# A change to a kernel

A Trainium2 kernel in raw Bass. Each change is traced through the code before it is run; then its result is given, and at the end why.

## The inputs

From the reference program:

~~~python
kernel_name = 'mk_macaron_d1_jaxref_r8_8325b7'
~~~

The reference program's inputs, by name, type and shape:

~~~text
L0_attn_x: float32 [32, 256, 128]
L0_attn_A_log: float32 [128, 16]
L0_attn_B_param: float32 [128, 16]
L0_attn_C_param: float32 [128, 16]
L0_attn_log_dt: float32 [128]
L0_attn_in_w: float32 [256, 128]
L0_attn_in_b: float32 [256]
L0_attn_out_w: float32 [128, 128]
L0_attn_out_b: float32 [128]
L0_attn_ln_g: float32 [128]
L0_attn_ln_b: float32 [128]
L0_ffn_gamma_x: float32 [128]
L0_ffn_gamma_slot: float32 [128]
L0_ffn_slot_embeds: float32 [8, 64, 128]
L0_ffn_w1: float32 [128, 512]
L0_ffn_w2: float32 [512, 128]
~~~

## The kernel

This version passes the check below. Parts that the changes do not touch are left out, as marked.

~~~python
import math
from contextlib import ExitStack
import concourse.bass as bass
from concourse import mybir
F32 = mybir.dt.float32
F32R = mybir.dt.float32r
F16 = mybir.dt.float16
BF16 = mybir.dt.bfloat16
ALU = mybir.AluOpType
ACT = mybir.ActivationFunctionType
AX = mybir.AxisListType.X
P = 128
LN_EPS = 1e-5
RMS_EPS = 1e-12
LOG_A_MIN = math.log(1e-8)
DT_MIN, DT_MAX = 1e-4, 1.0
CLIP = 10.0
HALF = 4096.0
WIDE = 32768.0
def macaron_kernel(nc, x_in, A_log, B_param, C_param, log_dt, in_w, in_b, out_w, out_b,
                   ln_g, ln_b, gamma_x, gamma_slot, slot_embeds, w1, w2, out):
    NB, SEQ, D = x_in.shape
    TT = SEQ // P
    NT = NB * TT
    NS = A_log.shape[1]
    SLOTS = slot_embeds.shape[0] * slot_embeds.shape[1]
    ST = SLOTS // P
    HID = w1.shape[1]
    HT = HID // P
    assert D == P and TT == 2 and ST == 4 and HT == 4 and NB % 2 == 0
    CH = 8
    NCH = D // CH
    RING = 6
    LAG0 = SEQ // 2 - 1
    KP = 384
    XCH = 8
    XB = NB // XCH
    x_dram = x_in.rearrange("b (h p) d -> p (b h) d", p=P)
    out_dram = out.rearrange("b (h p) d -> p (b h) d", p=P)
    resp_dram = nc.dram_tensor("resp_dram", [D, 2, KP], F16, kind="Internal")
    ctx = ExitStack()
    with ctx:
        def sb(name, shape, dt=F32, where=ctx):
            return where.enter_context(nc.sbuf_tensor(name, shape, dt))
        def psum(name, shape):
            return ctx.enter_context(nc.psum_tensor(name, shape, F32))
        def sem(name):
            return ctx.enter_context(nc.semaphore(name))
        x = sb("x", [P, NT, D])
        ident = sb("ident", [P, P])
        identb = sb("identb", [P, P], BF16)
        flip = sb("flip", [P, P])
# ... lines 53 to 55 left out
        seh = sb("seh", [P, SLOTS], F32R)
# ... lines 57 to 71 left out
        rstd = sb("rstd", [P, NT])
        mhalf = sb("mhalf", [P, ST])
        bn6 = sb("bn6", [P, 2, 6])
        bnm = sb("bnm", [P, 2, 6])
# ... lines 76 to 79 left out
        mT = sb("mT", [P, 2 * SEQ])
        upd = sb("upd", [P, TT, D])
        sig = sb("sig", [P, TT, D])
        rsig = sb("rsig", [P, TT, D])
        xn = sb("xn", [P, 2, TT, D + 1], F32)
        xTh = sb("xTh", [P, 2, SEQ], F32R)
        xTl = sb("xTl", [P, 2, SEQ], F32R)
        E_c = sb("E_c", [P, TT, SLOTS], F32)
        E_d = sb("E_d", [P, TT, SLOTS], F32)
        E_cTh = sb("E_cTh", [P, 2, ST, SEQ], F16)
        E_cTl = sb("E_cTl", [P, 2, ST, SEQ], F16)
        slots_n = sb("slots_n", [P, ST, D], F32)
        sTh = sb("sTh", [P, SLOTS], F32R)
        sTl = sb("sTl", [P, SLOTS], F32R)
        hT = sb("hT", [P, HT, SLOTS], F32)
        proch = sb("proch", [P, ST, D], F16)
        procl = sb("procl", [P, ST, D], F16)
        cscale = sb("cscale", [P, 1])
        colmax = sb("colmax", [P, ST], F32)
        ncolmax = sb("ncolmax", [P, ST], BF16)
        rowmax = sb("rowmax", [P, TT], F32)
        nrowmax = sb("nrowmax", [P, TT], F32)
        rowsum = sb("rowsum", [P, 2, TT], F32)
        rrow = sb("rrow", [P, TT], F32)
# ... lines 104 to 106 left out
        raw_w1 = sb("raw_w1", [P, HID], F32, setup)
        raw_se = sb("raw_se", [P, ST, D], F32, setup)
        raw_in = sb("raw_in", [P, 2, D], F32, setup)
        raw_out = sb("raw_out", [P, D], F32, setup)
# ... lines 111 to 129 left out
        bscale = sb("bscale", [P, 1], F32, setup)
        sq = sb("sq", [P, ST, D], F32, setup)
        ss = sb("ss", [P, ST], F32, setup)
        ms = sb("ms", [P, ST], F32, setup)
        sef = sb("sef", [P, ST], F32, setup)
        se_n = sb("se_n", [P, ST, D], F32, setup)
        w1g = sb("w1g", [P, HID], F32, setup)
        lags = sb("lags", [P, SEQ], F32, setup)
# ... lines 138 to 159 left out
        toep = sb("toep", [P, RING, CH, 2, SEQ], F16)
        res, resb, yg, updc = xc, xm, mT[:, SEQ:].rearrange("p (h d) -> p h d", h=TT), sig
        bankL = psum("bankL", [P, TT, SLOTS])
        bankT = psum("bankT", [P, 2, 512])
        bankH = psum("bankH", [P, 2, 512])
        bankM = psum("bankM", [P, 2, 512])
        LT = bankT[:, :, :].rearrange("p a (s t) -> p (a s) t", t=SEQ)
        SC = 130
# ... lines 168 to 174 left out
        seT_ps, se_s, w1h_s, w1_s = (sem(n) for n in ("seT_ps", "se_s", "w1h_s", "w1_s"))
        wsum_s, bound_ps, b2_s, rb_s, w2_s = (sem(n) for n in ("wsum_s", "bound_ps", "b2_s", "rb_s", "w2_s"))
        bias_s, ones_s, rstd_s, EcTh_s, proch_s = (sem(n) for n in ("bias_s", "ones_s", "rstd_s", "EcTh_s", "proch_s"))
# ... lines 178 to 183 left out
        mbn_s, mag_s, mvar_s = (sem(n) for n in ("mbn_s", "mag_s", "mvar_s"))
        xn_s, xT_ps, xTh_s, xT_s = (sem(n) for n in ("xn_s", "xT_ps", "xTh_s", "xT_s"))
        LT_ps, L_ps, Ld_ps = (sem(n) for n in ("LT_ps", "L_ps", "Ld_ps"))
        cmax_s, ncmax_s, rmax_s, nrmax_s = (sem(n) for n in ("cmax_s", "ncmax_s", "rmax_s", "nrmax_s"))
        Ec_s, Ed_s, EcT_ps, EcT_s = (sem(n) for n in ("Ec_s", "Ed_s", "EcT_ps", "EcT_s"))
        rrow_s, hrrow_s = sem("rrow_s"), sem("hrrow_s")
        slots_ps, rslot_s, slots_s = (sem(n) for n in ("slots_ps", "rslot_s", "slots_s"))
        sT_ps, sTh_s, sT_s = (sem(n) for n in ("sT_ps", "sTh_s", "sT_s"))
        h_ps, gelu_s, proc_ps, proc_s = (sem(n) for n in ("h_ps", "gelu_s", "proc_ps", "proc_s"))
        out_ps, x_s = sem("out_ps"), sem("x_s")
        mscale_s, xc_s, xm_s, mT_ps, mT_s = (sem(n) for n in ("mscale_s", "xc_s", "xm_s", "mT_ps", "mT_s"))
        uz_ps, e_s, zc_s, uh_s, u_s = (sem(n) for n in ("uz_ps", "e_s", "zc_s", "uh_s", "u_s"))
        e1_s, sig_s, z_s = (sem(n) for n in ("e1_s", "sig_s", "z_s"))
        conv_ps, y_s = sem("conv_ps"), sem("y_s")
        yg_s, ygT_ps, ygT_s, o_ps = (sem(n) for n in ("yg_s", "ygT_ps", "ygT_s", "o_ps"))
        rc_s, res_s, resb_s, upd_s, updc_s, mixed = (sem(n) for n in ("rc_s", "res_s", "resb_s", "upd_s", "updc_s", "mixed"))
        stored = sem("stored")
        block = ctx.enter_context(nc.Block())
        def steps(eng, body, first, loop_from, loop_to, last):
            for i in range(first, loop_from):
                body(i, i % 2, lambda k, i=i: 0 <= i + k < NB)
            with eng.Fori(0, (loop_to - loop_from) // 2, 1) as j:
                for p in range(2):
                    body(j * 2 + (loop_from + p), (loop_from + p) % 2, lambda k: True)
            for i in range(loop_to, last + 1):
                body(i, i % 2, lambda k, i=i: 0 <= i + k < NB)
        def h_bank(k):
            return (bankH[:, 0, :], bankH[:, 1, :], bankM[:, 0, :], bankH[:, 0, :])[k]
        def i_is(i, n):
            return type(i) is int and i == n
        def tile(t, n=1):
            return x[:, bass.ds(t, n), :]
        FFN1 = dict(first=-3, loop_from=3, loop_to=NB - 3, last=NB + 2)
        FFN2 = dict(first=-4, loop_from=2, loop_to=NB - 4, last=NB - 1)
        CONV_ROUNDS = NCH // RING
        def split3(eng, out_ap, ah, al, bh, bl, stop=True, start=True):
            eng.matmul(out_ap, ah, bh, start=start, stop=False)
            eng.matmul(out_ap, ah, bl, start=False, stop=False)
            return eng.matmul(out_ap, al, bh, start=False, stop=stop)
        def toeplitz(s, c, part, lag):
            return toep[:, s, c, part, lag:lag + P]
        def u_part(part, b):
            v = u[:, :, part, :].rearrange("p c (h b) -> p h c b", h=2)
            return v[:, :, :, bass.ds(b, 1)].rearrange("p h c o -> p h (c o)")
        u32 = u[:, :, :, :].rearrange("p c s n -> p (c s n)").bitcast(F32).rearrange("p (c n) -> p c n", n=2 * NB)
        def y_of(c, n):
            return u32[:, bass.ds(c, n), :]
        def conv_bank(s):
            b = (bankH, bankM, bankL)[s // 2]
            return b[:, s % 2, :].rearrange("p (c n) -> p c n", n=2 * NB)
        def conv_rounds(eng, chunk):
            with eng.Fori(0, CONV_ROUNDS, 1) as j:
                for s in range(RING):
                    chunk(j * RING + s, s, j)
            for s in range(NCH - CONV_ROUNDS * RING):
                chunk(CONV_ROUNDS * RING + s, s, CONV_ROUNDS)
# ... lines 240 to 278 left out
        def _(pool):
            pool.memset(ident[:, :], 0.0).then_inc(consts, 1)
            pool.memset(identb[:, :], 0.0).then_inc(consts, 1)
            pool.memset(flip[:, :], 0.0).then_inc(consts, 1)
            pool.wait_ge(consts, 3)
            for m in (ident, identb):
                pool.affine_select(out=m[:, :], in_=m[:, :], compare_op=ALU.not_equal, fill=1.0, base=0,
                                   pattern=[[-1, P]], channel_multiplier=1).then_inc(consts, 1)
# ... lines 287 to 295 left out
            def link(ins):
                count[0] += 1
                ins.then_inc(pool_seq, 1)
                pool.wait_ge(pool_seq, count[0])
            pool.wait_ge(se_floor, 1)
            pool.tensor_tensor(sef[:, :], ms[:, :], mhalf[:, :], ALU.pow).then_inc(se_scale, 1)
            pool.wait_ge(ssm_exp, 2)
            link(pool.tensor_scalar(dt[:, :], expdt[:, :], DT_MIN, DT_MAX, ALU.max, ALU.min))
            link(pool.tensor_scalar(logA[:, :], expA[:, :], dt[:, 0:1], -1.0, ALU.mult, ALU.mult))
            pool.tensor_scalar(logA[:, :], logA[:, :], LOG_A_MIN, 0.0, ALU.max, ALU.min).then_inc(logA_s, 1)
            def gains():
                link(pool.tensor_tensor(cb[:, :], Bp[:, :], Cp[:, :], ALU.mult))
# ... lines 308 to 311 left out
                while n:
                    link(pool.tensor_tensor(cbn[:, 0:n], cbn[:, 0:n], cbn[:, n:2 * n], ALU.add))
                    n //= 2
                link(pool.tensor_scalar(cbs[:, :], cbn[:, 0:1], 1e-18, 1.01 / HALF, ALU.max, ALU.mult))
                link(pool.tensor_tensor(rcbs[:, :], cbs[:, :], mone[:, :], ALU.pow))
                pool.tensor_scalar(cb[:, :], cb[:, :], rcbs[:, 0:1], None, ALU.mult).then_inc(cbs_s, 1)
                pool.wait_ge(cbs_s, 1)
            def response(q):
                n = NS // 2
                pool.wait_ge(powers_s, (q + 1) * n)
                mine = powers[:, q * n:(q + 1) * n, :]
                link(pool.tensor_tensor(mine, mine, cb[:, q * n:(q + 1) * n].unsqueeze(2).to_broadcast([P, n, SEQ]),
                                        ALU.mult))
                while n > 1:
                    n //= 2
                    link(pool.tensor_tensor(mine[:, 0:n, :], mine[:, 0:n, :], mine[:, n:2 * n, :], ALU.add))
                if q == 1:
                    link(pool.tensor_tensor(resp[:, :], powers[:, 0, :], powers[:, NS // 2, :], ALU.add))
            def response_parts():
                pool.memset(respp[:, :, 0:LAG0], 0.0).then_inc(resp_s, 1)
                pool.memset(respp[:, :, LAG0 + SEQ:KP], 0.0).then_inc(resp_s, 1)
                pool.tensor_copy(respp[:, 0, LAG0:LAG0 + SEQ], resp[:, :]).then_inc(resp_s, 1)
                pool.wait_ge(resp_s, 3)
                pool.tensor_tensor(respp[:, 1, LAG0:LAG0 + SEQ], resp[:, :], respp[:, 0, LAG0:LAG0 + SEQ],
                                   ALU.subtract).then_inc(resp_s, 1)
            def centred(dst, b, done, value):
                t = b * TT
                pool.tensor_tensor(dst, tile(t, TT), nmean[:, bass.ds(t, TT)].unsqueeze(2).to_broadcast([P, TT, D]),
                                   ALU.add).then_inc(done, 1)
                pool.wait_ge(done, value)
            def ffn_scale(base, i, par, has):
                if has(3):
                    pool.wait_ge(var_s, i + (base + 4))
                    pool.tensor_tensor(scale_x[:, 1 - par, :], floor_var[:, 1 - par, :], mhalf[:, 0:TT], ALU.pow)\
                        .then_inc(scale_s, 1)
# ... lines 347 to 374 left out
            def residual(i, has):
                c = i + 4
                if has(3):
                    pool.wait_ge(upd_s, c)
                centred(res[:, :, :], c, rc_s, i + 5)
                pool.tensor_tensor(res2[:, :, :], res[:, :, :],
                                   rstd[:, bass.ds(c * TT, TT)].unsqueeze(2).to_broadcast([P, TT, D]),
                                   ALU.mult).then_inc(res_s, 1)
                pool.wait_ge(res_s, i + 5)
                pool.tensor_tensor(resb[:, :, :], res2[:, :, :], obias[:, :].unsqueeze(1).to_broadcast([P, TT, D]),
                                   ALU.add).then_inc(resb_s, 1)
            def body2(i, par, has):
                if i_is(i, -4):
# ... lines 388 to 390 left out
                if has(4):
# ... lines 392 to 394 left out
                    pool.tensor_tensor(yg[:, :, :], y.rearrange("p h c o -> p h (c o)"),
                                       z[:, :, bass.ds(i + 4, 1), :].rearrange("p h o c -> p h (o c)"),
                                       ALU.mult).then_inc(yg_s, 1)
                    if not i_is(i, -4):
                        residual(i, has)
                ffn_scale(NB, i, par, has)
# ... lines 401 to 405 left out
        def _(act):
# ... lines 407 to 409 left out
            act.wait_ge(w_se, 16)
            for s in range(ST):
                e = act.activation(sq[:, s, :], raw_se[:, s, :], ACT.Square, accum_out=ss[:, s:s + 1])
            e.then_inc(se_sum, 1)
# ... lines 414 to 426 left out
            def second_half(base, i):
                act.wait_ge(sT_ps, i + (base + 1))
                act.activation(sTh[:, :], bankM[:, 0, :], ACT.Copy).then_inc(sTh_s, 1)
                for k in range(HT):
                    act.wait_ge(h_ps, i * HT + (base * HT + k + 1))
                    act.activation(hT[:, k, :], h_bank(k), ACT.Gelu).then_inc(gelu_s, 1)
            def combine_weights(base, i, nxt):
                act.wait_ge(nrmax_s, i + (base + 2))
                for t in range(TT):
                    act.activation(E_c[:, t, :], bankL[:, t, :], ACT.Exp, bias=nrowmax[:, t:t + 1],
                                   accum_out=rowsum[:, nxt, t:t + 1]).then_inc(Ec_s, 1)
            def parts(base, i, nxt, has):
                if has(0):
                    act.wait_ge(proc_ps, i + (base + 1))
                    act.activation(proch[:, :, :].rearrange("p s d -> p (s d)"), bankH[:, 1, :], ACT.Copy)\
                       .then_inc(proch_s, 1)
                if has(1):
                    act.wait_ge(Ld_ps, i + (base + 2))
                    act.activation(E_d[:, :, :], bankL[:, :, :], ACT.Exp).then_inc(Ed_s, 1)
                    act.wait_ge(EcT_ps, i + (base + 2))
                    act.activation(E_cTh[:, nxt, :, :], LT, ACT.Copy, scale=HALF).then_inc(EcTh_s, 1)
            def body1(i, par, has):
# ... lines 449 to 456 left out
                if has(-2):
                    uz = bankM[:, 0, :].rearrange("p (h r c) -> p h r c", h=2, r=2)
                    act.wait_ge(uz_ps, i - 1)
                    act.activation(u_part(0, i - 2), uz[:, :, 0, :], ACT.Copy).then_inc(uh_s, 1)
# ... lines 461 to 465 left out
            def body2(i, par, has):
                if has(0):
                    second_half(NB, i)
                if has(1):
                    combine_weights(NB, i, 1 - par)
                if has(4):
                    act.wait_ge(ygT_ps, i + 5)
                    act.activation(mT[:, 0:SEQ], bankH[:, 0, 0:SEQ], ACT.Copy).then_inc(ygT_s, 1)
                parts(NB, i, 1 - par, has)
            steps(act, body1, **FFN1)
            act.sem_inc(y_s, RING)
            def take_y(c, s, j):
                act.wait_ge(conv_ps, c + 1)
                act.activation(y_of(c * CH, CH), conv_bank(s), ACT.Copy).then_inc(y_s, 1)
# ... lines 480 to 482 left out
        def _(dve):
            count = [0]
            def link(ins):
                count[0] += 1
                ins.then_inc(dve_seq, 1)
                dve.wait_ge(dve_seq, count[0])
# ... lines 489 to 495 left out
            dve.wait_ge(w_g, 32)
            dve.wait_ge(w_se, 16)
            link(dve.tensor_tensor(gslot[:, :], gslot[:, :], gxrow[:, :], ALU.mult))
            dve.tensor_tensor(se_n[:, :, :], raw_se[:, :, :],
                              gslot[:, :].unsqueeze(1).to_broadcast([P, ST, D]), ALU.mult).then_inc(se_row, 1)
            dve.wait_ge(se_sum, 1)
            dve.tensor_scalar(ms[:, :], ss[:, :], 1.0 / D, RMS_EPS * RMS_EPS / D, ALU.mult, ALU.max).then_inc(se_floor, 1)
            def slots_scale():
                dve.wait_ge(se_row, 1)
                dve.wait_ge(se_scale, 1)
                for s in range(ST):
                    e = dve.tensor_scalar(se_n[:, s, :], se_n[:, s, :], sef[:, s:s + 1], None, ALU.mult)
                e.then_inc(se_row, 1)
            def slots_parts():
                dve.wait_ge(seT_ps, 1)
                link(dve.tensor_copy(seh[:, :], bankH[:, 0, :]))
                dve.tensor_tensor(sel[:, :], bankH[:, 0, :], seh[:, :].bitcast(F32), ALU.subtract).then_inc(se_s, 1)
            def w1_parts():
                dve.wait_ge(w_w1, 32)
                dve.wait_ge(w1h_s, 1)
                link(dve.tensor_scalar(w1g[:, :], raw_w1[:, :], gxcol[:, 0:1], None, ALU.mult))
                dve.tensor_tensor(w1l[:, :], w1g[:, :], w1h[:, :].bitcast(F32), ALU.subtract).then_inc(w1_s, 1)
            def in_rows():
                dve.wait_ge(w_io, 112)
                link(dve.tensor_tensor(inw[:, :, :], raw_in[:, :, :],
                                       brow[:, :].unsqueeze(1).to_broadcast([P, 2, D]), ALU.mult))
                link(dve.reduce_sum(bias[:, :], inw[:, :, :], AX))
                link(dve.tensor_tensor(bias[:, :], bias[:, :], inb[:, :], ALU.add))
                link(dve.tensor_tensor(inw[:, :, :], raw_in[:, :, :],
                                       grow[:, :].unsqueeze(1).to_broadcast([P, 2, D]), ALU.mult))
                link(dve.tensor_tensor(insq[:, 0, :], inw[:, 0, :], inw[:, 0, :], ALU.mult))
                link(dve.reduce_sum(n2[:, :], insq[:, 0, :], AX))
                dve.tensor_scalar(n2[:, :], n2[:, :], float(D) * 1.01, 1e-30, ALU.mult, ALU.max).then_inc(n2_s, 1)
            def in_scale():
                dve.wait_ge(n2_s, 1)
                dve.wait_ge(nrm_s, 1)
                link(dve.tensor_scalar(nbias[:, :], bias[:, 0:1], -1.0, None, ALU.mult))
                link(dve.tensor_tensor(nbias[:, :], bias[:, 0:1], nbias[:, :], ALU.max))
                link(dve.scalar_tensor_tensor(out=ubound[:, :], in0=n2[:, :], scalar=nrm[:, 0:1], in1=nbias[:, :],
                                              op0=ALU.mult, op1=ALU.add))
                link(dve.tensor_scalar(ubound[:, :], ubound[:, :], 1.0 / HALF, None, ALU.mult))
                link(dve.reciprocal(rub[:, :], ubound[:, :]))
                link(dve.tensor_scalar(inw[:, 0, :], inw[:, 0, :], rub[:, 0:1], None, ALU.mult))
                link(dve.tensor_scalar(bias[:, 0:1], bias[:, 0:1], rub[:, 0:1], None, ALU.mult))
                dve.wait_ge(cbs_s, 1)
                dve.tensor_scalar(oscale[:, :], ubound[:, :], cbs[:, 0:1], None, ALU.mult).then_inc(in_row, 1)
            def in_parts():
                dve.wait_ge(inT_ps, 1)
                link(dve.tensor_copy(brep[:, :], bankH[:, 0, 0:2 * D]))
                dve.tensor_copy(inT[:, :], bankM[:, 0, 0:2 * D])
                dve.tensor_scalar(outT[:, :], bankM[:, 0, 2 * D:3 * D], oscale[:, 0:1], None, ALU.mult)\
                   .then_inc(bias_s, 1)
            def bias_parts():
                link(dve.tensor_copy(binh[:, :], brep[:, :]))
                link(dve.tensor_tensor(brep[:, :], brep[:, :], binh[:, :].bitcast(F32), ALU.subtract))
                dve.tensor_copy(binh[64:P, :], brep[64:P, :]).then_inc(mix_set, 1)
            def proc_bound():
                dve.wait_ge(bound_ps, 1)
                link(dve.reduce_max(w2max[:, :], bankH[:, 1, 0:D], AX))
                link(dve.tensor_tensor(b2[:, :], w2max[:, :], bankH[:, 1, D:D + 1], ALU.mult))
                dve.tensor_scalar(b2[:, :], b2[:, :], D * 1.01 / (WIDE * WIDE), 1e-30, ALU.mult, ALU.max)\
                   .then_inc(b2_s, 1)
            def w2_scale():
                dve.wait_ge(rb_s, 1)
                dve.wait_ge(w_w2, 16)
                dve.tensor_scalar(w2s[:, :, :], raw_w2[:, :, :], rb[:, 0:1], None, ALU.mult).then_inc(w2_s, 1)
                link(dve.reciprocal(bscale[:, :], rb[:, :]))
                link(dve.tensor_scalar(cscale[:, :], bscale[:, :], 0.5 / HALF, None, ALU.mult))
            def silu_z(i):
                z_b = z[:, :, bass.ds(i - 3, 1), :].rearrange("p h o c -> p h (o c)")
                dve.wait_ge(e1_s, i - 2)
                dve.reciprocal(rsig[:, :, :], upd[:, :, :]).then_inc(sig_s, 1)
                dve.wait_ge(sig_s, i - 2)
                dve.wait_ge(zc_s, i - 2)
                dve.tensor_tensor(z_b, z_b, rsig[:, :, :], ALU.mult).then_inc(z_s, 1)
            def ffn_body(base, i, par, has):
                first = base == 0
                nxt = 1 - par
                if has(0):
                    dve.wait_ge(sTh_s, i + (base + 1))
                    dve.tensor_tensor(sTl[:, :], bankM[:, 0, :], sTh[:, :].bitcast(F32), ALU.subtract).then_inc(sT_s, 1)
                if has(1):
                    if first and has(-1):
                        dve.wait_ge(x_s, i)
                    if not first and has(3):
                        dve.wait_ge(mixed, i + 4)
                    dve.wait_ge(LT_ps, i + (base + 2))
                    dve.reduce_max(colmax[:, :], LT, AX).then_inc(cmax_s, 1)
                    dve.wait_ge(L_ps, i + (base + 2))
                    dve.reduce_max(rowmax[:, :], bankL[:, :, :], AX).then_inc(rmax_s, 1)
                    dve.wait_ge(rmax_s, i + (base + 2))
                    dve.tensor_scalar(nrowmax[:, :], rowmax[:, :], -1.0, None, ALU.mult).then_inc(nrmax_s, 1)
                    dve.wait_ge(cmax_s, i + (base + 2))
                    dve.tensor_scalar(ncolmax[:, :], colmax[:, :], -1.0, None, ALU.mult).then_inc(ncmax_s, 1)
                elif first and has(-1):
                    dve.wait_ge(x_s, i)
                elif not first and has(3):
                    dve.wait_ge(mixed, i + 4)
                if first and i_is(i, -2):
                    slots_scale()
                if has(2):
                    dve.wait_ge(xT_ps, i + (base + 3))
                    dve.tensor_copy(xTh[:, par, :], bankM[:, 1, 0:SEQ]).then_inc(xTh_s, 1)
                    dve.wait_ge(xTh_s, i + (base + 3))
                    dve.tensor_tensor(xTl[:, par, :], bankM[:, 1, 0:SEQ], xTh[:, par, :].bitcast(F32),
                                      ALU.subtract).then_inc(xT_s, 1)
                if first and i_is(i, -2):
                    slots_parts()
                if first and i_is(i, -1):
                    proc_bound()
                    w1_parts()
                if has(3):
                    if first and type(i) is int and (i + 3) % XB == 0:
                        dve.wait_ge(x_in_s[(i + 3) // XB], 16)
                    if first and i_is(i, 2):
                        for c in range((i + 3) // XB + 1, XCH):
                            dve.wait_ge(x_in_s[c], 16)
                    for t in range(TT):
                        e = dve.bn_stats(bn6[:, t, :], tile((i + 3) * TT + t).rearrange("p o d -> p (o d)"))
                    e.then_inc(bn_s, 1)
                again = first and has(-1)
                if again:
                    for t in range(TT):
                        e = dve.bn_stats(bnm[:, t, :], tile((i - 1) * TT + t).rearrange("p o d -> p (o d)"))
                    e.then_inc(mbn_s, 1)
                if first and i_is(i, 0):
                    in_rows()
                if first and i_is(i, 1):
                    in_scale()
                if first and i_is(i, 2):
                    bias_parts()
                draining = type(i) is int and i >= NB
                if first and has(-3):
                    dve.wait_ge(e_s, i - 2)
                    dve.tensor_scalar(upd[:, :, :], sig[:, :, :], 1.0, None, ALU.add).then_inc(e1_s, 1)
                    if not draining:
                        silu_z(i)
                if has(3):
                    dve.wait_ge(bn_s, i + (base + 4))
                if again:
                    dve.wait_ge(mbn_s, i)
                if has(0):
                    dve.wait_ge(proch_s, i + (base + 1))
                    dve.tensor_tensor(procl[:, :, :].rearrange("p s d -> p (s d)"), bankH[:, 1, :],
                                      proch[:, :, :].rearrange("p s d -> p (s d)"), ALU.subtract).then_inc(proc_s, 1)
                if has(3):
                    for t in range(TT):
                        e = dve.bn_aggr(mean_var[:, nxt, t, :], bn6[:, t, :])
                    e.then_inc(mv_s, 1)
                if again:
                    for t in range(TT):
                        e = dve.bn_aggr(new_mv[:, t, :], bnm[:, t, :])
                    e.then_inc(mag_s, 1)
                if has(1):
                    dve.wait_ge(EcTh_s, i + (base + 2))
                    dve.scalar_tensor_tensor(out=E_cTl[:, nxt, :, :], in0=LT, scalar=HALF, in1=E_cTh[:, nxt, :, :],
                                             op0=ALU.mult, op1=ALU.subtract).then_inc(EcT_s, 1)
                if has(3):
                    dve.wait_ge(mv_s, i + (base + 4))
                    dve.tensor_scalar(floor_var[:, nxt, :], mean_var[:, nxt, :, 1],
                                      LN_EPS * RMS_EPS * RMS_EPS / D, None, ALU.max).then_inc(var_s, 1)
                if again:
                    dve.wait_ge(mag_s, i)
                    dve.tensor_scalar(mix_var[:, 0, nxt, :], new_mv[:, :, 1], 1.0 + LN_EPS, LN_EPS * LN_EPS,
                                      ALU.mult, ALU.add)
                    dve.tensor_scalar(mix_var[:, 1, nxt, :], new_mv[:, :, 1], LN_EPS, None, ALU.add).then_inc(mvar_s, 1)
                    dve.tensor_scalar(nmean[:, bass.ds((i - 1) * TT, TT)], new_mv[:, :, 0], -1.0, None, ALU.mult)\
                       .then_inc(mvar_s, 1)
                if first and i_is(i, 1):
                    in_parts()
                if first and has(-2):
                    uz = bankM[:, 0, :].rearrange("p (h r c) -> p h r c", h=2, r=2)
                    dve.wait_ge(uh_s, i - 1)
                    dve.wait_ge(zc_s, i - 1)
                    dve.tensor_tensor(u_part(1, i - 2), uz[:, :, 0, :], u_part(0, i - 2), ALU.subtract).then_inc(u_s, 1)
                if not first and has(4):
                    dve.wait_ge(resb_s, i + 5)
                    dve.wait_ge(o_ps, i + 5)
                    dve.tensor_tensor(upd[:, :, :], bankM[:, 0, 0:SEQ].rearrange("p (h d) -> p h d", h=2),
                                      resb[:, :, :], ALU.add).then_inc(upd_s, 1)
                    dve.wait_ge(upd_s, i + 5)
                    dve.tensor_scalar(updc[:, :, :], upd[:, :, :], CLIP, -CLIP, ALU.min, ALU.max).then_inc(updc_s, 1)
                    dve.wait_ge(updc_s, i + 5)
                    dve.tensor_tensor(tile((i + 4) * TT, TT), tile((i + 4) * TT, TT), updc[:, :, :], ALU.add)\
                       .then_inc(mixed, 1)
                if first and i_is(i, -1):
                    w2_scale()
                if has(1):
                    dve.reciprocal(rrow[:, :], rowsum[:, nxt, :]).then_inc(rrow_s, 1)
                    dve.wait_ge(rrow_s, i + (base + 2))
                    dve.tensor_scalar(hrrow[:, nxt, :], rrow[:, :], cscale[:, 0:1], None, ALU.mult).then_inc(hrrow_s, 1)
                    dve.wait_ge(slots_ps, i + (base + 2))
                    dve.reciprocal(rslot[:, :, :], slot_ps[:, :, :, D]).then_inc(rslot_s, 1)
                    dve.wait_ge(rslot_s, i + (base + 2))
                    dve.tensor_tensor(slots_n[:, :, :].rearrange("p (a s) d -> p a s d", a=2), slot_ps[:, :, :, 0:D],
                                      rslot[:, :, :].unsqueeze(3).to_broadcast([P, 2, 2, D]), ALU.mult)\
                       .then_inc(slots_s, 1)
                if has(3):
                    dve.wait_ge(scale_s, i + (base + 4))
                    for t in range(TT):
                        e = dve.tensor_scalar(xn[:, nxt, t, 0:D].unsqueeze(1), tile((i + 3) * TT + t),
                                              mean_var[:, nxt, t, 0:1], scale_x[:, nxt, t:t + 1],
                                              ALU.subtract, ALU.mult)
                    e.then_inc(xn_s, 1)
                if has(0):
                    dve.wait_ge(hrrow_s, i + (base + 1))
                    dve.wait_ge(out_ps, i + (base + 1))
                    for t in range(TT):
                        n = i * TT + t
                        e = dve.scalar_tensor_tensor(out=tile(n), in0=bankM[:, 1, t * D:(t + 1) * D].unsqueeze(1),
                                                     scalar=hrrow[:, par, t:t + 1], in1=tile(n),
                                                     op0=ALU.mult, op1=ALU.add)
                    e.then_inc(x_s, 1)
                if first and has(-3) and draining:
                    silu_z(i)
            steps(dve, lambda i, par, has: ffn_body(0, i, par, has), **FFN1)
            steps(dve, lambda i, par, has: ffn_body(NB, i, par, has), **FFN2)
        @block.tensor
        def _(pe):
            def combine(par, t):
                dst = bankM[:, 1, t * D:(t + 1) * D]
                for s in range(ST):
                    eh, el = (m[:, par, s, t * P:(t + 1) * P] for m in (E_cTh, E_cTl))
                    pe.matmul(dst, eh, proch[:, s, :], start=(s == 0), stop=False)
                    pe.matmul(dst, eh, procl[:, s, :], start=False, stop=False)
                    e = pe.matmul(dst, el, proch[:, s, :], start=False, stop=(s == ST - 1))
                return e
            def set_up_slots():
                pe.wait_ge(se_row, 2)
                for s in range(ST):
                    e = pe.transpose(bankH[:, 0, s * P:(s + 1) * P], se_n[:, s, :], ident[:, :])
                e.then_inc(seT_ps, 1)
                pe.wait_ge(ones_s, 1)
                pe.wait_ge(wsum_s, 2)
                for k in range(HT):
                    pe.matmul(bankH[:, 1, 0:D], ones[:, :], w2sq[:, k, :], start=(k == 0), stop=(k == HT - 1))
                pe.matmul(bankH[:, 1, D:D + 1], ones[:, :], w1sum[:, :], start=True, stop=True).then_inc(bound_ps, 1)
            def set_up_mixer():
                pe.wait_ge(in_row, 1)
                pe.wait_ge(w_io, 112)
                for r in range(2):
                    pe.transpose(bankM[:, 0, r * D:(r + 1) * D], inw[:, r, :], ident[:, :])
                    pe.matmul(bankH[:, 0, r * D:(r + 1) * D], bias[:, r:r + 1].to_broadcast([P, P]), ident[:, :],
                              start=True, stop=True)
                pe.transpose(bankM[:, 0, 2 * D:3 * D], raw_out[:, :], ident[:, :]).then_inc(inT_ps, 1)
            def ffn_body(base, i, par, has):
                first = base == 0
                nxt = 1 - par
                side = has(-2) if first else has(4)
                n_side = i - 1 if first else i + 5
                if has(1):
                    pe.wait_ge(xT_s, i + (base + 2))
                    if first and i_is(i, -1):
                        pe.wait_ge(se_s, 1)
                    if has(0):
                        pe.wait_ge(EcT_s, i + (base + 1))
                    for s in range(ST):
                        e = pe.matmul(LT[:, s, :], seh[:, s * P:(s + 1) * P], xTh[:, nxt, :], start=True, stop=True)
                    e.then_inc(LT_ps, 1)
                if has(0):
                    pe.wait_ge(slots_s, i + (base + 1))
                    if first and has(-3):
                        pe.wait_ge(u_s, i - 2)
                    if not first:
                        pe.wait_ge(upd_s, min(i + 4, NB) if type(i) is int else i + 4)
                    for s in range(ST):
                        e = pe.transpose(bankM[:, 0, s * P:(s + 1) * P], slots_n[:, s, :], ident[:, :])
                    e.then_inc(sT_ps, 1)
                if has(1):
                    for t in range(TT):
                        e = split3(pe, bankL[:, t, :], xTh[:, nxt, t * P:(t + 1) * P], xTl[:, nxt, t * P:(t + 1) * P],
                                   seh[:, :], sel[:, :])
                    e.then_inc(L_ps, 1)
                if has(2):
                    pe.wait_ge(xn_s, i + (base + 3))
                    if has(-1):
                        pe.wait_ge(x_s, i + base)
                    if has(1):
                        pe.wait_ge(xT_s, i + (base + 2))
                    for t in range(TT):
                        e = pe.transpose(bankM[:, 1, t * P:(t + 1) * P], xn[:, par, t, 0:D], ident[:, :])
                    e.then_inc(xT_ps, 1)
                if first and i_is(i, -2):
                    set_up_slots()
                if has(0):
                    pe.wait_ge(sT_s, i + (base + 1))
                    if first and i_is(i, 0):
                        pe.wait_ge(w1_s, 1)
                        pe.wait_ge(w2_s, 1)
                    for k in range(HT):
                        if k == 3:
                            pe.wait_ge(gelu_s, i * HT + (base * HT + 1))
                        split3(pe, h_bank(k), w1h[:, k * P:(k + 1) * P], w1l[:, k * P:(k + 1) * P],
                               sTh[:, :], sTl[:, :]).then_inc(h_ps, 1)
                    for k in range(2):
                        pe.wait_ge(gelu_s, i * HT + (base * HT + 2 + k))
                        project(k)
                if side:
                    if has(0):
                        pe.wait_ge(gelu_s, i * HT + (base * HT + HT))
                    if first:
                        pe.wait_ge(xm_s, n_side)
                        for t in range(TT):
                            pe.transpose(bankH[:, 0, t * P:(t + 1) * P], xm[:, t, :], ident[:, :])
                            e = pe.transpose(bankH[:, 0, SEQ + t * P:SEQ + (t + 1) * P], xm[:, t, :], flip[:, :])
                        e.then_inc(mT_ps, 1)
                    else:
                        pe.wait_ge(yg_s, n_side)
                        for t in range(TT):
                            e = pe.transpose(bankH[:, 0, t * P:(t + 1) * P], yg[:, t, :], ident[:, :])
                        e.then_inc(ygT_ps, 1)
                if has(0):
                    pe.wait_ge(gelu_s, i * HT + (base * HT + HT))
                    project(2)
                    project(3).then_inc(proc_ps, 1)
                if has(1):
                    pe.wait_ge(Ec_s, i * TT + ((base + 2) * TT))
                    pe.wait_ge(ncmax_s, i + (base + 2))
                    for t in range(TT):
                        for s in range(ST):
                            e = pe.matmul(bankL[:, t, s * P:(s + 1) * P], ncolmax[:, s:s + 1].to_broadcast([P, P]),
                                          identb[:, :], start=False, stop=True, skip_group_check=True)
                    e.then_inc(Ld_ps, 1)
                    for s in range(ST):
                        for t in range(TT):
                            e = pe.transpose(LT[:, s, t * P:(t + 1) * P], E_c[:, t, s * P:(s + 1) * P], ident[:, :])
                    e.then_inc(EcT_ps, 1)
                if first and i_is(i, 1):
                    set_up_mixer()
                if side and first:
                    pe.wait_ge(mT_s, n_side)
                    if i_is(i, 2):
                        pe.wait_ge(mix_set, 1)
                        pe.wait_ge(ones_s, 2)
                    if not has(0):
                        pe.wait_ge(u_s, i - 2)
                    for t in range(TT):
                        dst = bankM[:, 0, t * 2 * D:(t + 1) * 2 * D]
                        pe.matmul(dst, oneh[:, :], binh[:, :], start=True, stop=False, skip_group_check=True)
                        pe.matmul(dst[:, 0:D], mT[:, SEQ + t * P:SEQ + (t + 1) * P], inT[:, 0:D],
                                  start=False, stop=True, skip_group_check=True)
                        e = pe.matmul(dst[:, D:2 * D], mT[:, t * P:(t + 1) * P], inT[:, D:2 * D],
                                      start=False, stop=True, skip_group_check=True)
                    e.then_inc(uz_ps, 1)
                if side and not first:
                    pe.wait_ge(ygT_s, n_side)
                    if not has(0) and has(3):
                        pe.wait_ge(upd_s, i + 4)
                    for t in range(TT):
                        e = pe.matmul(bankM[:, 0, t * D:(t + 1) * D], mT[:, t * P:(t + 1) * P], outT[:, :],
                                      start=True, stop=True)
                    e.then_inc(o_ps, 1)
                if has(0):
                    pe.wait_ge(proc_s, i + (base + 1))
                    if has(2):
                        pe.wait_ge(xT_s, i + (base + 3))
                    combine(par, 0)
                if has(1):
                    pe.wait_ge(Ed_s, i + (base + 2))
                    if first and i_is(i, -1):
                        pe.wait_ge(b2_s, 1)
                    if first and i_is(i, 1):
                        pe.wait_ge(bias_s, 1)
                    if side:
                        pe.wait_ge(mT_s if first else ygT_s, n_side)
                    for s in range(ST):
                        for t in range(TT):
                            e = pe.matmul(slot_ps[:, s // 2, s % 2, 0:D + 1], E_d[:, t, s * P:(s + 1) * P],
                                          xn[:, nxt, t, :], start=(t == 0), stop=(t == TT - 1))
                    e.then_inc(slots_ps, 1)
                if has(0):
                    combine(par, 1).then_inc(out_ps, 1)
            def project(k):
                for s in range(ST):
                    e = pe.matmul(bankH[:, 1, s * D:(s + 1) * D], hT[:, k, s * P:(s + 1) * P], w2s[:, k, :],
                                  start=(k == 0 and s == 0), stop=(k == HT - 1), skip_group_check=True)
                return e
            pe.wait_ge(consts, 10)
            steps(pe, lambda i, par, has: ffn_body(0, i, par, has), **FFN1)
            pe.wait_ge(u_s, NB)
            pe.wait_ge(x_s, NB)
            def convolve(g, s, j):
                pe.wait_ge(toep_s[s], j * 32 + 32)
                pe.wait_ge(y_s, g + 1)
                for c in range(CH):
                    dst = conv_bank(s)[:, c, :]
                    uc = u[:, bass.ds(g * CH + c, 1), :, :]
                    uh = uc[:, :, 0, :].rearrange("p o n -> p (o n)")
                    ul = uc[:, :, 1, :].rearrange("p o n -> p (o n)")
                    near = [toeplitz(s, c, part, 0) for part in range(2)]
                    far = [toeplitz(s, c, part, P) for part in range(2)]
                    pe.matmul(dst, near[0], uh, start=True, stop=False, skip_group_check=True)
                    pe.matmul(dst, near[0], ul, start=False, stop=False, skip_group_check=True)
                    pe.matmul(dst, near[1], uh, start=False, stop=False, skip_group_check=True)
                    pe.matmul(dst[:, NB:], far[0], uh[:, 0:NB], start=False, stop=False, skip_group_check=True)
                    pe.matmul(dst[:, NB:], far[0], ul[:, 0:NB], start=False, stop=False, skip_group_check=True)
                    e = pe.matmul(dst[:, NB:], far[1], uh[:, 0:NB], start=False, stop=True, skip_group_check=True)
                e.then_inc(conv_ps, 1)
            conv_rounds(pe, convolve)
            steps(pe, lambda i, par, has: ffn_body(NB, i, par, has), **FFN2)
_INS = ['L0_attn_x', 'L0_attn_A_log', 'L0_attn_B_param', 'L0_attn_C_param', 'L0_attn_log_dt', 'L0_attn_in_w',
        'L0_attn_in_b', 'L0_attn_out_w', 'L0_attn_out_b', 'L0_attn_ln_g', 'L0_attn_ln_b', 'L0_ffn_gamma_x',
        'L0_ffn_gamma_slot', 'L0_ffn_slot_embeds', 'L0_ffn_w1', 'L0_ffn_w2']
def kernel(**inputs):
    import numpy as _np
    import concourse.bacc as _bacc
    from concourse import mybir as _mybir
    from concourse.bass_utils import run_bass_kernel_spmd as _run
    nc = _bacc.Bacc("TRN2", target_bir_lowering=False, num_devices=1)
    arrays, args = {}, []
    for name in _INS:
        a = _np.ascontiguousarray(inputs[name])
        arrays[f"in_{name}"] = a
        args.append(nc.dram_tensor(f"in_{name}", a.shape, _mybir.dt.from_np(a.dtype), kind="ExternalInput").ap())
    args.append(nc.dram_tensor("out_x", inputs['L0_attn_x'].shape, _mybir.dt.from_np(_np.dtype("float32")),
                               kind="ExternalOutput").ap())
    macaron_kernel(nc, *args)
    return _run(nc, [arrays], core_ids=[0]).results[0]["out_x"]
~~~

## The check

Each version is built for the chip and then run in the instruction-level simulator with its race detector on. The run must end, and the outputs must be finite and agree with the reference within bounds. A version can fail by a data race, a semaphore race, a deadlock, NaN or inf, wrong values, a read of memory that it has not written, or a refusal by the build. The simulator fills memory that was never written with NaN and refuses most reads of bytes that still belong to an earlier tile. The race detector takes semaphore waits and drains, with what follows from them, as order. Queue order serves between TensorE's matmuls and transposes, except in the row-tile case below; on another engine it does not order a compute instruction's write after an earlier compute instruction's read, whatever the distance. It also counts as data races, when nothing orders them, two engines on one PSUM bank and 32-partition quadrant, reads included; two matmuls from different row tiles of one tiling mode into one bank and quadrant; and two Pool instructions in which different Q7 cores both read or both write the same 16 partitions, the cores being counted from each operand's start partition. A wait on an engine's compute instruction covers its earlier compute instructions. Most reads of SBUF or PSUM bytes last written under another tensor's name are refused, padding included.

## Change 1, to the kernel above

~~~diff
--- before.py
+++ after.py
@@ -668,24 +668,29 @@
                     dve.wait_ge(uh_s, i - 1)
                     dve.wait_ge(zc_s, i - 1)
                     dve.tensor_tensor(u_part(1, i - 2), uz[:, :, 0, :], u_part(0, i - 2), ALU.subtract).then_inc(u_s, 1)
-                if not first and has(4):
+                side = not first and has(4)
+                if side:
                     dve.wait_ge(resb_s, i + 5)
                     dve.wait_ge(o_ps, i + 5)
                     dve.tensor_tensor(upd[:, :, :], bankM[:, 0, 0:SEQ].rearrange("p (h d) -> p h d", h=2),
                                       resb[:, :, :], ALU.add).then_inc(upd_s, 1)
+                if first and i_is(i, -1):
+                    w2_scale()
+                if has(1):
+                    dve.reciprocal(rrow[:, :], rowsum[:, nxt, :]).then_inc(rrow_s, 1)
+                if side:
                     dve.wait_ge(upd_s, i + 5)
                     dve.tensor_scalar(updc[:, :, :], upd[:, :, :], CLIP, -CLIP, ALU.min, ALU.max).then_inc(updc_s, 1)
-                    dve.wait_ge(updc_s, i + 5)
-                    dve.tensor_tensor(tile((i + 4) * TT, TT), tile((i + 4) * TT, TT), updc[:, :, :], ALU.add)\
-                       .then_inc(mixed, 1)
-                if first and i_is(i, -1):
-                    w2_scale()
-                if has(1):
-                    dve.reciprocal(rrow[:, :], rowsum[:, nxt, :]).then_inc(rrow_s, 1)
+                if has(1):
                     dve.wait_ge(rrow_s, i + (base + 2))
                     dve.tensor_scalar(hrrow[:, nxt, :], rrow[:, :], cscale[:, 0:1], None, ALU.mult).then_inc(hrrow_s, 1)
                     dve.wait_ge(slots_ps, i + (base + 2))
                     dve.reciprocal(rslot[:, :, :], slot_ps[:, :, :, D]).then_inc(rslot_s, 1)
+                if side:
+                    dve.wait_ge(updc_s, i + 5)
+                    dve.tensor_tensor(tile((i + 4) * TT, TT), tile((i + 4) * TT, TT), updc[:, :, :], ALU.add)\
+                       .then_inc(mixed, 1)
+                if has(1):
                     dve.wait_ge(rslot_s, i + (base + 2))
                     dve.tensor_tensor(slots_n[:, :, :].rearrange("p (a s) d -> p a s d", a=2), slot_ps[:, :, :, 0:D],
                                       rslot[:, :, :].unsqueeze(3).to_broadcast([P, 2, 2, D]), ALU.mult)\
@@ -743,15 +748,6 @@
                 nxt = 1 - par
                 side = has(-2) if first else has(4)
                 n_side = i - 1 if first else i + 5
-                if has(1):
-                    pe.wait_ge(xT_s, i + (base + 2))
-                    if first and i_is(i, -1):
-                        pe.wait_ge(se_s, 1)
-                    if has(0):
-                        pe.wait_ge(EcT_s, i + (base + 1))
-                    for s in range(ST):
-                        e = pe.matmul(LT[:, s, :], seh[:, s * P:(s + 1) * P], xTh[:, nxt, :], start=True, stop=True)
-                    e.then_inc(LT_ps, 1)
                 if has(0):
                     pe.wait_ge(slots_s, i + (base + 1))
                     if first and has(-3):
@@ -761,6 +757,15 @@
                     for s in range(ST):
                         e = pe.transpose(bankM[:, 0, s * P:(s + 1) * P], slots_n[:, s, :], ident[:, :])
                     e.then_inc(sT_ps, 1)
+                if has(1):
+                    pe.wait_ge(xT_s, i + (base + 2))
+                    if first and i_is(i, -1):
+                        pe.wait_ge(se_s, 1)
+                    if has(0):
+                        pe.wait_ge(EcT_s, i + (base + 1))
+                    for s in range(ST):
+                        e = pe.matmul(LT[:, s, :], seh[:, s * P:(s + 1) * P], xTh[:, nxt, :], start=True, stop=True)
+                    e.then_inc(LT_ps, 1)
                 if has(1):
                     for t in range(TT):
                         e = split3(pe, bankL[:, t, :], xTh[:, nxt, t * P:(t + 1) * P], xTl[:, nxt, t * P:(t + 1) * P],
@@ -845,11 +850,6 @@
                         e = pe.matmul(bankM[:, 0, t * D:(t + 1) * D], mT[:, t * P:(t + 1) * P], outT[:, :],
                                       start=True, stop=True)
                     e.then_inc(o_ps, 1)
-                if has(0):
-                    pe.wait_ge(proc_s, i + (base + 1))
-                    if has(2):
-                        pe.wait_ge(xT_s, i + (base + 3))
-                    combine(par, 0)
                 if has(1):
                     pe.wait_ge(Ed_s, i + (base + 2))
                     if first and i_is(i, -1):
@@ -864,6 +864,10 @@
                                           xn[:, nxt, t, :], start=(t == 0), stop=(t == TT - 1))
                     e.then_inc(slots_ps, 1)
                 if has(0):
+                    pe.wait_ge(proc_s, i + (base + 1))
+                    if has(2):
+                        pe.wait_ge(xT_s, i + (base + 3))
+                    combine(par, 0)
                     combine(par, 1).then_inc(out_ps, 1)
             def project(k):
                 for s in range(ST):
~~~

### Trace

1. Hunks in order.
- Hunk 1 (DVE): the FFN2 side chain (`upd`, `updc`=`sig`, x tile; `upd_s`, `updc_s`, `mixed`) is interleaved with the `rrow`/`hrrow`/`rslot` chain. No instruction or wait is added or removed.
- Hunks 2-3 (PE): the `LT` matmuls (bankT, `LT_ps`), with waits `xT_s`, `se_s`, `EcT_s`, move after the `slots_n` transposes (bankM[:,0], `sT_ps`).
- Hunks 4-5 (PE): `combine(par, 0)` (bankM[:,1]), with waits `proc_s`, `xT_s`, moves after the `slot_ps` matmuls (`slots_ps`).

2. Hunk 1, read-after-write on DVE. `updc` still follows `dve.wait_ge(upd_s, i + 5)`, the tile add `updc_s`, `hrrow` `rrow_s`, `slots_n` `rslot_s`. At i=-4: `upd_s`≥1, `updc_s`≥1, each incremented once in that trip. All four edges survive.

3. Is the `rowsum[:, nxt, :]` read still ordered after ACT's accumulate? It follows `dve.wait_ge(EcTh_s, i + (base + 2))` earlier in the trip, and ACT issues `combine_weights` before the `E_cTh` copy. A wait on an engine's compute instruction covers its earlier compute instructions. Closed.

4. Write-after-read of `rrow` and `rslot` across trips. The `rrow` write now precedes the `upd_s`/`updc_s` waits. Its earlier reader is `hrrow` of trip i-1; `slots_n` comes later on DVE, PE waits `slots_s` at i+base+1, and DVE in trip i waits `sTh_s`, which follows `sT_ps`. At the first reuse (i=0, has(0) true) this chain exists, as at every later trip with has(1). `rslot`'s reader is `slots_n` itself, covered by the same chain.

5. Deadlock in hunk 1? The `mixed` increment now sits behind `dve.wait_ge(slots_ps, ...)`. The printed waiter on `mixed` is DVE in the next trip (`mixed, i + 4`), and no printed PE wait names it. For i=-4..-2 has(1) is false and the order is unchanged. Any waiter on `mixed` in the left-out store and pool lines cannot be examined. Printed pool work follows `upd_s`, whose position is unchanged.

6. Hunks 2-3: do the transposes into bankM[:,0] lose needed waits? They no longer follow `xT_s` i+base+2 and `EcT_s` i+base+1. They keep `pe.wait_ge(slots_s, i + (base + 1))`. In DVE trip i-1 the `slots_n` write comes after `xTl` (count i+base+2) and `E_cTl` (count i+base+1), so `slots_s` covers both. Earlier readers of bankM[:,0]: `sTl` of trip i-1 (DVE, before `slots_n`), `sTh` (ACT, via `sTh_s`), gelu k=2 (PE waited `gelu_s` in trip i-1), `upd` via `upd_s`, `uz` via `u_s`. `in_parts` at i=1 precedes `slots_n` in that trip. All are covered.

7. The `LT` matmuls gain the waits `slots_s`, `u_s`, `upd_s` ahead of them. Cycle? These come from DVE trip i-1: `slots_s` i+base+1, `upd_s` i+4 (side at i-1 gives count i+4), `u_s` i-2. DVE trip i-1 needs only PE trip i-1. DVE trip i waits `sTh_s` and then `LT_ps`, which matches the new PE order. `split3` into bankL still follows `xT_s` and, at i=-1, `se_s`, where has(0) is false and the order is unchanged. At i=NB-1 only the transposes run.

8. Hunks 4-5: the `slot_ps` matmuls lose `pe.wait_ge(proc_s, i + (base + 1))` and `xT_s` i+base+3. The definition of `slot_ps` is left out (lines 168-174), so its bank is not printed.

9. The printed lines restrict it. Shape [P,2,2,≥129] with `SC = 130` spans two banks. Besides `Ed_s`, for the operand `E_d`, the printed guards on the slot matmuls are `b2_s` at i=-1 (last read of bankH[:,1] in `proc_bound`), `bias_s` at i=1 (read of bankH[:,0] in `in_parts`) and `mT_s`/`ygT_s` (read of bankH[:,0]). All three name bankH. bankT is read by `E_cTl` with no wait before these matmuls, and bankM[:,1] receives `combine`. So these guards point to `slot_ps` occupying bankH[:,0] and bankH[:,1].

10. Who reads bankH[:,1] in the same trip? At i=0, `project(3).then_inc(proc_ps, 1)` gives 1. ACT copies `proch` from `bankH[:, 1, :]`, then DVE reads it for `procl` with `.then_inc(proc_s, 1)`. The slot matmuls with s=2,3 write `slot_ps[:, 1, ...]`. Their remaining waits: `Ed_s`≥2 follows the `proch` copy on ACT, which covers the ACT read. For DVE's `procl`, the latest DVE increment PE has waited on in trip 0 is `ncmax_s`≥2, plus `w1_s`/`w2_s` from trip -1 and `sT_s`; all are issued before `procl`. `side` is false at i=0. ACT's `E_d` waits only on `Ld_ps`, from PE. Nothing orders the PE write after the DVE read. The Trainium skill, "PSUM — Partial Sum Buffer", states that a TensorE write and a VectorE read on one bank and quadrant collide even at different addresses.

11. `combine(par, 0)` keeps both waits. DVE's `procl` and `xTl` precede its `slots_ps` wait, so there is no cycle.

12. Weighing: hunks 1-3 close. The loss of `proc_s` ahead of the slot matmuls leaves PE's write to bankH[:,1] unordered against DVE's `procl` read, from FFN1 trip i=0 onward and on every schedule. Wrong values could follow but come second. The forecast is a data race, with the placement of `slot_ps` in bankH inferred from the printed guards.

Verdict before the run: it fails with a data race (chance of passing: 5 in 100).

### Result

The version failed with a data race.

~~~text
PsumBankConflict: PSUM bank conflict (core 0): PE WRITE(bankH) and the earlier DVE READ(bankH) both use PSUM bank 5, partitions 0-31, and nothing orders them: the earlier instruction is DVE instruction #75 and engine PE is only synchronized with DVE instructions through #63.
Prior Instruction I-1248 : DVE TensorTensor wait:S[proch_s]>=1 out=[dt.float16@procl_set:[[512, 128], [1, 512]]] in=[dt.float32@bankH_set+512:[[1024, 128], [1, 512]], dt.float16@proch_set:[[512, 128], [1, 512]]] op=AluOpType.subtract  update:S[proc_s]++1
Current Instruction I-2445 :  PE Matmult out=[dt.float32@bankH_set+512:[[1024, 128], [1, 129]]] in=[dt.float32@xn_set+258:[[516, 128], [1, 129]], dt.float32@E_d_set+256:[[1024, 128], [1, 128]]] start_tensor_calc=True stop_tensor_calc=False tile_size=(128, 128) tile_position=(0, 0) 
~~~

## Trying a fix

Step 10 found this fault. The message's I-1248 is the `procl` subtraction, DVE #75, which updates `proc_s`. I-2445 is the slot matmul for s=2, t=0, writing `bankH` at +512. PE is synchronized only through #63, and bank 5 confirms step 9's inferred placement.

~~~diff
--- before.py
+++ after.py
@@ -852,4 +852,6 @@
                     e.then_inc(o_ps, 1)
                 if has(1):
+                    if has(0):
+                        pe.wait_ge(proc_s, i + (base + 1))
                     pe.wait_ge(Ed_s, i + (base + 2))
                     if first and i_is(i, -1):
~~~

The `proc_s` wait puts the `procl` read, and the `proch` copy before it, ahead of every slot matmul, while both `combine` calls stay behind them. DVE issues `procl` before waiting on `slots_ps`, so no cycle appears. The count matches the original guard, and has(0) excludes trips without a projection. The moved LT matmuls and DVE side chain keep their orders; the remaining risk is a hidden conflict involving left-out lines. Chance of passing: 92 in 100.

The patched version passed the check.

The run confirms that the added `proc_s` wait closes the reported conflict; the patched version was not run on a chip. The patch cures the fault and keeps the new order of slot matmuls and `combine`. It gives up any overlap of slot matmuls with the `procl` read. One wait ahead of both blocks, under `if has(0):`, would serve both. No run tested hunks 1 to 3 alone.

## Why change 1 failed

The deciding rule is the check's: two engines on one PSUM bank and quadrant need an order, reads included. The Trainium skill, "PSUM — Partial Sum Buffer", agrees: a TensorE write overlapping a VectorE read there raises `PSUM_COLLISION`, and the read mostly returns wrong data. A chip could meet this fault too, whenever the two accesses overlap in time (not run). Before the change, the `proc_s` wait at the head of `combine(par, 0)` stood ahead of the slot matmuls and guarded them as well.

The trace in hindsight. Two clauses overreach. Step 12 has the write unordered from FFN1 trip i=0 onward, but at i=1 `pe.wait_ge(bias_s, 1)` covers `procl`, because `in_parts` follows it on DVE. Step 4 has DVE wait for `sTh_s` in every later trip with has(1), but in the FFN2 trip i=-1 has(0) is false and DVE makes no such wait; the reuse there is covered by the `sTh_s` wait for NB in the FFN1 trip i=NB-1. Step 10 decided the case by naming the conflicting pair at i=0. Step 9 rested on a left-out definition and inferred the place of `slot_ps` from printed guards; `bankH_set+512` in the message confirms it. Step 5 left open any waiter on `mixed` in unprinted lines. The patched version keeps that DVE order and runs to the end in the simulator. The later `xT_s` wait of step 8 needs no copy ahead of the slot matmuls: DVE issues `xTl` before `procl`, so the `proc_s` wait covers it. The trace named no second fault, and the run showed none.

To carry over. When a block of TensorE work moves later in its queue, list the waits that travel with it. For every matmul that now runs ahead of those waits, find which other engines read or write its PSUM bank and quadrant, or write its operands, and whether a remaining wait covers each of those accesses.
